# A change to a kernel

A Trainium2 kernel in Tile for eight cores. Each change is traced through the code before it is run; then its result is given, and at the end why.

## The inputs

From the reference program:

~~~python
kernel_name = 'mk_prb_d1_jaxref_r8_40f6f4'
~~~

The reference program's inputs, by name, type and shape, before any split over the cores:

~~~text
L0_attn_x: bfloat16 [2, 1024, 256]
L0_attn_Wq: bfloat16 [256, 256]
L0_attn_Wk: bfloat16 [64, 256]
L0_attn_Wv: bfloat16 [64, 256]
L0_attn_Wo: bfloat16 [256, 256]
L0_ffn_router_w: bfloat16 [256, 8]
L0_ffn_shared_gate: bfloat16 [256, 256]
L0_ffn_shared_up: bfloat16 [256, 256]
L0_ffn_shared_down: bfloat16 [256, 256]
L0_ffn_w_gate: bfloat16 [8, 256, 128]
L0_ffn_w_up: bfloat16 [8, 256, 128]
L0_ffn_w_down: bfloat16 [8, 128, 256]
~~~

## The kernel

This version passes the check below.

~~~python
import math
from contextlib import ExitStack
import numpy as np
import concourse.bass as bass
from concourse import mybir
BF = mybir.dt.bfloat16
F32 = mybir.dt.float32
I32 = mybir.dt.int32
ACT = mybir.ActivationFunctionType
ALU = mybir.AluOpType
AX = mybir.AxisListType
SCALE = 1.0 / math.sqrt(8.0)
EPS = 1e-5
LN_C = math.log(3.2 / math.sqrt(8.0))
NB = 2
SB = 3
FW = 264
VW = 72
MW = 64 + VW
ALL = [list(range(8))]
def input_shard_spec():
    return {"L0_attn_x": ("core_a", ("core_b", "hbm"), None)}
def rope_table():
    inv = 1.0 / 10000.0 ** (np.arange(0, 8, 2, dtype=np.float32) / 8)
    fr = np.outer(np.arange(1024, dtype=np.float32), inv).astype(np.float32)
    emb = np.concatenate([fr, fr], -1).astype(np.float64)
    sin = np.sin(emb)
    sin[:, 0:4] *= -1.0
    t = np.concatenate([np.cos(emb), sin], -1).astype(np.float32)
    return np.ascontiguousarray(t.reshape(8, 128, 16).transpose(1, 0, 2).reshape(128, 128))
def kernel(tc, ins, outs):
    nc = tc.nc
    out = outs[0]
    x = ins["L0_attn_x"]
    tab = nc.inline_tensor(rope_table(), name="rope_tab")
    quarter = nc.sync.partition_id() % 4
    with (
        tc.sbuf_pool(name="cst", bufs=1) as cp,
        tc.sbuf_pool(name="wrk", bufs=2) as wp,
        ExitStack() as pools,
        ExitStack() as stack,
    ):
        first = ExitStack()
        pp = first.enter_context(tc.psum_pool(name="pp", bufs=7))
        pz = first.enter_context(tc.psum_pool(name="pz", bufs=1))
        stack.enter_context(tc.manual_schedule())
        nc.scalar.preload_act_table_set("natural_log_exp_and_others")
        wkv = cp.tile([128, 2, 128], BF, name="wkv")
        wq = cp.tile([128, 2, 256], BF, name="wq")
        nc.scalar.dma_start(out=wq[:], in_=ins["L0_attn_Wq"].rearrange("(c p) f -> p c f", p=128))
        nc.scalar.dma_start(out=wkv[:, 0, :], in_=ins["L0_attn_Wk"].rearrange("o (c f) -> (o c) f", c=2))
        xk = cp.tile([128, 2, 256], BF, name="xk")
        nc.sync.dma_start(out=xk[:], in_=x[0].rearrange("(t p) f -> p t f", p=128))
        cs = cp.tile([128, 2, 16], F32, name="cs")
        nc.sync.dma_start(out=cs[:].rearrange("p t f -> p (t f)"), in_=tab[:, bass.ds(quarter * 32, 32)])
        nc.sync.dma_start(out=wkv[:, 1, :], in_=ins["L0_attn_Wv"].rearrange("o (c f) -> (o c) f", c=2))
        wo = cp.tile([128, 2, 256], BF, name="wo")
        rw = cp.tile([128, 2, 8], BF, name="rw")
        wg = cp.tile([128, 8, 2, 128], BF, name="wg")
        wu = cp.tile([128, 8, 2, 128], BF, name="wu")
        wd = cp.tile([128, 8, 256], BF, name="wd")
        sg = cp.tile([128, 2, 256], BF, name="sg")
        su = cp.tile([128, 2, 256], BF, name="su")
        sd = cp.tile([128, 2, 256], BF, name="sd")
        for w, src in (
            (rw, ins["L0_ffn_router_w"].rearrange("(c p) e -> p c e", p=128)),
            (wo, ins["L0_attn_Wo"].rearrange("(c p) f -> p c f", p=128)),
            (sg, ins["L0_ffn_shared_gate"].rearrange("(p c) f -> p c f", c=2)),
            (su, ins["L0_ffn_shared_up"].rearrange("(p c) f -> p c f", c=2)),
            (wg, ins["L0_ffn_w_gate"].rearrange("e (p c) f -> p e c f", c=2)),
            (wu, ins["L0_ffn_w_up"].rearrange("e (p c) f -> p e c f", c=2)),
            (wd, ins["L0_ffn_w_down"].rearrange("e p f -> p e f")),
            (sd, ins["L0_ffn_shared_down"].rearrange("(c p) f -> p c f", p=128)),
        ):
            nc.sync.dma_start(out=w[:], in_=src)
        idb = cp.tile([128, 128], BF, name="idb")
        nc.gpsimd.memset(idb[:], 0.0)
        nc.gpsimd.affine_select(
            out=idb[:], in_=idb[:], compare_op=ALU.not_equal, fill=1.0, base=0, pattern=[[-1, 128]], channel_multiplier=1
        )
        wz = cp.tile([128, 512], BF, name="wz")
        nc.vector.memset(wz[:], 0.0)
        ones = cp.tile([128, 128], BF, name="ones")
        nc.vector.memset(ones[:], 1.0)
        epst = cp.tile([128, 1], F32, name="epst")
        nc.vector.memset(epst[:], EPS)
        tiny = cp.tile([128, 1], F32, name="tiny")
        nc.vector.memset(tiny[:], 1e-12)
        Kp = cp.tile([128, 8, 2, 4, 32], BF, name="Kp")
        Qp = cp.tile([128, 2, 4, 2, 4, 32], BF, name="Qp")
        Va = cp.tile([128, 8 * VW + 32], BF, name="Va")
        Vv = Va[:, 0 : 8 * VW].rearrange("p (k v) -> p k v", v=VW)
        msg = cp.tile([128, 2, MW], BF, name="msg")
        gath = cp.tile([128, 8, 2, MW], BF, name="gath")
        others = {}
        for eng in (nc.vector, nc.gpsimd):
            p = eng.partition_id()
            others[eng] = [(p // 4) * 4 + (p + i) % 4 for i in range(1, 4)]
        nc.vector.memset(Kp[:].rearrange("p a b c d -> p (a b c d)"), 0.0)
        nc.vector.memset(Qp[:, 0].rearrange("p b c d e -> p (b c d e)"), 0.0)
        nc.vector.memset(Kp[:, :, :, :, 8:9].rearrange("p a b c d -> p (a b c) d"), -1.0)
        nc.gpsimd.memset(msg[:].rearrange("p k v -> p (k v)"), 1.0)
        nc.gpsimd.memset(Va[:, 8 * VW :], 0.0)
        nc.gpsimd.memset(Qp[:, 1].rearrange("p b c d e -> p (b c d e)"), 0.0)
        fin = [cp.tile([128, 256], BF, name="fin0"), cp.tile([128, FW], BF, name="fin1")]
        nc.gpsimd.memset(fin[1][:, 256:FW], 0.0)
        WT = cp.tile([128, 2, 384], BF, name="WT")
        ws = cp.tile([128, 384], F32, name="ws")
        wj = cp.tile([128, 128], F32, name="wj")
        wsq = cp.tile([128, 1], F32, name="wsq")
        bm = cp.tile([128, 8], F32, name="bm")
        bmw = cp.tile([128, 8], BF, name="bmw")
        kss = cp.tile([128, 8], F32, name="kss")
        stats = cp.tile([128, 2, 6], F32, name="stats")
        mv = cp.tile([128, 2, 2], F32, name="mv")
        lnv = cp.tile([128, 2, 1], F32, name="lnv")
        rstd = cp.tile([128, 2, 1], F32, name="rstd")
        negm = cp.tile([128, 2, 1], F32, name="negm")
        sbias = cp.tile([128, 2, 1], F32, name="sbias")
        csr = cp.tile([128, 2, 16], F32, name="csr")
        xT = cp.tile([128, 2, 2, 128], BF, name="xT")
        KT = cp.tile([128, 8, 2, 128], BF, name="KT")
        QT = [[cp.tile([128, 4, 512], BF, name=f"QT{t}{h}") for h in range(2)] for t in range(2)]
        for t in range(2):
            for h in range(2):
                nc.gpsimd.memset(QT[t][h][:].rearrange("p g f -> p (g f)"), 0.0)
        def warm(w, n, cols=512):
            for _ in range(n):
                nc.tensor.matmul(w[:, 0:cols], lhsT=wz[:, 0:128], rhs=wz[:, 0:cols], start=True, stop=True)
        def rope(eng, dsts, src, c, tmp):
            shape = list(src.shape)
            cc = c[:, :, 0:8].unsqueeze(2).broadcast_to(shape)
            lo = c[:, :, 8:12].unsqueeze(2).broadcast_to(shape[:3] + [4])
            hi = c[:, :, 12:16].unsqueeze(2).broadcast_to(shape[:3] + [4])
            eng.tensor_tensor(tmp[0], src, cc, ALU.mult)
            eng.tensor_tensor(tmp[1][:, :, :, 0:4], src[:, :, :, 4:8], lo, ALU.mult)
            eng.tensor_tensor(tmp[1][:, :, :, 4:8], src[:, :, :, 0:4], hi, ALU.mult)
            for d in dsts:
                eng.tensor_tensor(d, tmp[0], tmp[1], ALU.add)
        own = [cp.tile([128, 384], F32, name=f"own{t}") for t in range(2)]
        def own_project(po, t, c0, c1):
            for ic in range(2):
                nc.tensor.matmul(po[:, 0 : c1 - c0], lhsT=xT[:, t, ic, :], rhs=WT[:, ic, c0:c1], start=ic == 0, stop=ic == 1)
        def own_center(po, o, t, c0, c1):
            nc.vector.scalar_tensor_tensor(own[t][:, c0:c1], ws[:, c0:c1], negm[:, t, :], po[:, c0 - o : c1 - o], ALU.mult, ALU.add)
        def k_slots(k0, n):
            return Kp[:, k0 : k0 + n].rearrange("p k h g s -> p k (h g) s")[:, :, :, 0:8]
        def k_rope(eng, t):
            tk = wp.tile([128, 2, 1, 8, 8], F32, name="tk")
            m = msg[:, t : t + 1, 0:64].rearrange("p k (j d) -> p k j d", d=8)
            s = own[t][:, 128:192].rearrange("p (k j d) -> p k j d", k=1, d=8)
            rope(eng, [k_slots(t, 1), m], s, csr[:, t : t + 1, :], [tk[:, 0], tk[:, 1]])
        def v_scale(t):
            v = msg[:, t, 64:MW].rearrange("p (j s) -> p j s", s=9)[:, :, 0:8]
            nc.vector.tensor_scalar(v, own[t][:, 192:256].rearrange("p (j d) -> p j d", d=8), rstd[:, t, :], None, ALU.mult)
        def k_transpose(pt, k0, n):
            for k in range(n):
                for h in range(2):
                    nc.tensor.transpose(pt[:, k, h, :], Kp[:, k0 + k, h].rearrange("p g s -> p (g s)"), idb[:])
        def k_trans(k0, n=2):
            pt = pm.tile([128, n, 2, 128], BF, name="ptk", tag="m")
            k_transpose(pt, k0, n)
            nc.vector.tensor_copy(KT[:, k0 : k0 + n].rearrange("p k h t -> p (k h t)"), pt[:].rearrange("p k h t -> p (k h t)"))
        lnp = {}
        def q_src(t, h):
            return own[t][:, h * 256 : h * 256 + 128]
        def q_log(t, h):
            sq = wp.tile([128, 16, 8], F32, name="sq")
            s3 = q_src(t, h).rearrange("p (h d) -> p h d", d=8)
            nc.vector.tensor_tensor(sq[:], s3, s3, ALU.mult)
            q2 = wp.tile([128, 16], F32, name="q2")
            nc.vector.tensor_reduce(q2[:], sq[:], AX.X, ALU.add)
            pr = wp.tile([128, 4, 4], F32, name="pr")
            nc.vector.tensor_tensor(
                pr[:], q2[:].rearrange("p (j r) -> p j r", r=4), kss[:, h * 4 : h * 4 + 4].unsqueeze(2).broadcast_to([128, 4, 4]), ALU.mult
            )
            lnp[t, h] = wp.tile([128, 4, 4], F32, name="lnp", bufs=4)
            nc.scalar.activation(lnp[t, h][:], pr[:], ACT.Ln, bias=tiny[:])
        def q_dst(t, h):
            return Qp[:, t, :, h].rearrange("p r g s -> p g r s")
        def q_exp(t, h):
            nc.scalar.activation(q_dst(t, h)[:, :, :, 8], lnp[t, h][:], ACT.Exp, bias=sbias[:, t, :], scale=0.5)
        def q_rope(t, h):
            tq = wp.tile([128, 2, 4, 4, 8], F32, name="tq")
            c = csr[:, t : t + 1, :].broadcast_to([128, 4, 16])
            rope(nc.vector, [q_dst(t, h)[:, :, :, 0:8]], q_src(t, h).rearrange("p (j r d) -> p j r d", r=4, d=8), c, [tq[:, 0], tq[:, 1]])
        def q_trans(t, h):
            pt = pm.tile([128, 4, 128], BF, name="ptq", tag="m")
            for r in range(4):
                nc.tensor.transpose(pt[:, r, :], Qp[:, t, r, h].rearrange("p g s -> p (g s)"), idb[:])
            q = wp.tile([128, 4, 128], BF, name="qall")
            nc.vector.tensor_copy(q[:], pt[:])
            for g in range(4):
                gs = slice(32 * g, 32 * g + 32)
                nc.sync.dma_start(out=QT[t][h][gs, g, :], in_=q[gs].rearrange("p r q -> p (r q)"))
        Q0, K, V, Q1 = (0, 128), (128, 192), (192, 256), (256, 384)
        zt = pz.tile([128, 512], F32, name="zt")
        def bank(name, dtype=F32):
            return pp.tile([128, 512 if dtype == F32 else 1024], dtype, name=name, tag="b")
        def wq_copy(eng, oc, pt, o):
            eng(WT[:, :, oc * 256 : oc * 256 + 128], pt[:, o : o + 256].rearrange("p (c o) -> p c o", c=2))
        def wkv_copy(eng, n, pt, o):
            eng(WT[:, :, 128 + n * 64 : 192 + n * 64], pt[:, o : o + 128].rearrange("p (o c) -> p c o", c=2))
        def wq_transpose(oc, pt, o):
            for ic in range(2):
                nc.tensor.transpose(pt[:, o + ic * 128 : o + ic * 128 + 128], wq[:, oc, ic * 128 : ic * 128 + 128], idb[:])
        def w_sums(pt, c0, c1):
            for ic in range(2):
                nc.tensor.matmul(pt[:, 0 : c1 - c0], lhsT=ones[:], rhs=WT[:, ic, c0:c1], start=ic == 0, stop=ic == 1)
        pwk, pwq = bank("pwk", BF), bank("pwq", BF)
        px = [bank("px0", BF), bank("px1", BF)]
        pws = bank("pws")
        po = [bank("po0"), bank("po1")]
        warm(zt, 5)
        for ic in range(2):
            nc.tensor.transpose(px[0][:, ic * 128 : ic * 128 + 128], xk[:, 0, ic * 128 : ic * 128 + 128], idb[:])
        nc.vector.tensor_reduce(bm[:], idb[:].rearrange("p (g d) -> p g d", d=16), AX.X, ALU.add)
        nc.vector.bn_stats(stats[:, 0, :], xk[:, 0])
        nc.vector.bn_aggr(mv[:, 0, :], stats[:, 0, :])
        nc.scalar.copy(xT[:, 0].rearrange("p a b -> p (a b)"), px[0][:, 0:256])
        warm(zt, 1, 256)
        wq_transpose(0, pwq, 0)
        wq_copy(nc.vector.tensor_copy, 0, pwq, 0)
        warm(zt, 1, 256)
        nc.tensor.transpose(pwk[:, 0:128], wkv[:, 0, :], idb[:])
        wkv_copy(nc.scalar.copy, 0, pwk, 0)
        nc.scalar.activation(wj[:], wkv[:, 0, :], ACT.Square, accum_out=wsq[:])
        for ic in range(2):
            nc.tensor.transpose(px[1][:, ic * 128 : ic * 128 + 128], xk[:, 1, ic * 128 : ic * 128 + 128], idb[:])
        w_sums(pws, 0, 192)
        own_project(po[0], 0, 0, 192)
        nc.vector.bn_stats(stats[:, 1, :], xk[:, 1])
        nc.vector.bn_aggr(mv[:, 1, :], stats[:, 1, :])
        nc.vector.tensor_scalar(negm[:], mv[:, :, 0:1], -1.0, None, ALU.mult)
        nc.scalar.activation(lnv[:], mv[:, :, 1:2], ACT.Ln, bias=epst[:])
        nc.scalar.activation(rstd[:], lnv[:], ACT.Exp, scale=-0.5)
        nc.scalar.copy(xT[:, 1].rearrange("p a b -> p (a b)"), px[1][:, 0:256])
        nc.vector.tensor_scalar(bmw[:], bm[:], wsq[:], None, ALU.mult)
        pwv = bank("pwv", BF)
        pws2 = bank("pws2")
        nc.tensor.transpose(pwv[:, 256:384], wkv[:, 1, :], idb[:])
        wq_transpose(1, pwv, 0)
        nc.tensor.matmul(pws2[:, 192:200], lhsT=ones[:], rhs=bmw[:], start=True, stop=True)
        nc.vector.tensor_copy(ws[:, 0:192], pws[:, 0:192])
        own_center(po[0], 0, 0, *Q0)
        own_center(po[0], 0, 0, *K)
        nc.vector.tensor_tensor(csr[:], cs[:], rstd[:].broadcast_to([128, 2, 16]), ALU.mult)
        k_rope(nc.gpsimd, 0)
        nc.vector.tensor_copy(kss[:], pws2[:, 192:200])
        q_log(0, 0)
        nc.vector.tensor_scalar(sbias[:], lnv[:], -0.5, LN_C, ALU.mult, ALU.add)
        own_project(po[1], 1, 0, 192)
        own_center(po[1], 0, 1, *K)
        k_rope(nc.gpsimd, 1)
        wkv_copy(nc.scalar.copy, 1, pwv, 256)
        wq_copy(nc.scalar.copy, 1, pwv, 0)
        q_exp(0, 0)
        q_rope(0, 0)
        w_sums(pws2, 192, 384)
        pob = [bank("po0b"), bank("po1b")]
        for t in range(2):
            own_project(pob[t], t, 192, 384)
        warm(zt, 6, 256)
        pk0, pq = bank("pk0", BF), [bank("pqa", BF), bank("pqb", BF)]
        for h in range(2):
            nc.tensor.transpose(pk0[:, h * 128 : h * 128 + 128], Kp[:, 0, h].rearrange("p g s -> p (g s)"), idb[:])
        nc.scalar.copy(KT[:, 0].rearrange("p h t -> p (h t)"), pk0[:, 0:256])
        for b in range(2):
            for r in range(4):
                nc.tensor.transpose(pq[b][:, r * 128 : r * 128 + 128], Qp[:, 0, r, 0].rearrange("p g s -> p (g s)"), idb[:])
        nc.vector.tensor_copy(ws[:, 192:384], pws2[:, 0:192])
        for g in range(4):
            gs = slice(32 * g, 32 * g + 32)
            (nc.vector.tensor_copy if g % 2 == 0 else nc.scalar.copy)(QT[0][0][gs, g, :], pq[g % 2][gs, 0:512])
        for t in range(2):
            own_center(pob[t], 192, t, *V)
            v_scale(t)
        own_center(pob[0], 192, 0, *Q1)
        own_center(pob[1], 192, 1, *Q1)
        own_center(po[1], 0, 1, *Q0)
        first.close()
        psc = pools.enter_context(tc.psum_pool(name="psc", bufs=SB, reuse_waits="tile"))
        pacc = pools.enter_context(tc.psum_pool(name="pacc", bufs=1, reuse_waits="tile"))
        pm = pools.enter_context(tc.psum_pool(name="pm", bufs=1, reuse_waits="tile"))
        with tc.collective(replica_groups=ALL, shared_outs=[gath[:]], sems=1) as cc:
            (recv,) = cc.sems
            inc = cc.remote_dma_broadcast_einops(
                gath[:].rearrange("p r k f -> p r (k f)"), msg[:].rearrange("p k f -> p (k f)"), remote_sem=recv, repeat="R p f -> S p R f"
            )
            cc.wait_inc(recv, inc, acquire=[gath[:]])
        nc.gpsimd.tensor_copy(Vv[:, 0:2], msg[:, :, 64:MW])
        def unpack_k():
            for i, s in enumerate(others[nc.vector]):
                k0 = 2 + 2 * i
                src = gath[:, bass.ds(s, 1), :, 0:64].rearrange("p o k (j d) -> p (o k) j d", d=8)
                nc.vector.tensor_copy(k_slots(k0, 2), src)
        def unpack_v():
            for i, s in enumerate(others[nc.gpsimd]):
                k0 = 2 + 2 * i
                nc.gpsimd.tensor_copy(Vv[:, k0 : k0 + 2], gath[:, bass.ds(s, 1), :, 64:MW].rearrange("p o k f -> p (o k) f"))
        wsr = cp.tile([128, 8], F32, name="wsr")
        res = cp.tile([128, 2, 256], F32, name="res")
        xn = cp.tile([128, 2, 256], BF, name="xn")
        xnT = cp.tile([128, 2, 256], BF, name="xnT")
        comb = cp.tile([128, 2, 8], BF, name="comb")
        cb = cp.tile([128, 8, 256], BF, name="cb")
        hT = cp.tile([128, 10, 256], BF, name="hT")
        WoT = cp.tile([128, 2, 256], BF, name="WoT")
        def ffn_prep():
            for t in range(2):
                nc.vector.tensor_scalar(xn[:, t, :], xk[:, t, :], negm[:, t, :], rstd[:, t, :], ALU.add, ALU.mult)
            pt = pm.tile([128, 2, 2, 128], BF, name="ptx", tag="m")
            for ic in range(2):
                for t in range(2):
                    nc.tensor.transpose(pt[:, ic, t, :], xn[:, t].rearrange("p (f c) -> p c f", c=2)[:, ic, :], idb[:])
            nc.vector.tensor_copy(xnT[:].rearrange("p a b -> p (a b)"), pt[:].rearrange("p a b c -> p (a b c)"))
        def router():
            pr = pm.tile([128, 3, 8], F32, name="prt", tag="m")
            for ic in range(2):
                nc.tensor.matmul(pr[:, 2, :], lhsT=ones[:], rhs=rw[:, ic, :], start=ic == 0, stop=ic == 1)
            for t in range(2):
                for ic in range(2):
                    nc.tensor.matmul(pr[:, t, :], lhsT=xT[:, t, ic, :], rhs=rw[:, ic, :], start=ic == 0, stop=ic == 1)
            nc.vector.tensor_copy(wsr[:], pr[:, 2, :])
            lg = wp.tile([128, 2, 8], F32, name="lg")
            for t in range(2):
                nc.vector.scalar_tensor_tensor(lg[:, t], wsr[:], negm[:, t, :], pr[:, t, :], ALU.mult, ALU.add)
            nc.vector.tensor_tensor(lg[:], lg[:], rstd[:].broadcast_to([128, 2, 8]), ALU.mult)
            m8 = wp.tile([128, 2, 8], F32, name="m8")
            for t in range(2):
                nc.vector.max(m8[:, t], lg[:, t])
            dl = wp.tile([128, 2, 8], F32, name="dl")
            nc.vector.tensor_tensor(dl[:], lg[:], m8[:, :, 0:1].broadcast_to([128, 2, 8]), ALU.subtract)
            pe = wp.tile([128, 2, 8], F32, name="pe")
            nc.scalar.activation(pe[:], dl[:], ACT.Exp)
            mk = wp.tile([128, 2, 8], F32, name="mk")
            for t in range(2):
                nc.vector.tensor_scalar(mk[:, t], lg[:, t], m8[:, t, 1:2], 0.5, ALU.is_ge, ALU.mult)
            return pe, mk
        routed = []
        def router_b():
            pe, mk = routed.pop()
            sm = wp.tile([128, 2], F32, name="sm")
            nc.vector.tensor_reduce(sm[:], pe[:], AX.X, ALU.add)
            rs = wp.tile([128, 2], F32, name="rs")
            nc.vector.reciprocal(rs[:], sm[:])
            for t in range(2):
                nc.vector.scalar_tensor_tensor(comb[:, t, :], pe[:, t], rs[:, t : t + 1], mk[:, t], ALU.mult, ALU.mult)
        def ffn_comb(b0):
            pc = pm.tile([128, 2, 256], F32, name="pc", tag="m")
            for b in range(2):
                for t in range(2):
                    e = b0 + b
                    nc.tensor.matmul(
                        pc[:, b, t * 128 : t * 128 + 128], lhsT=comb[:, t, e : e + 1].broadcast_to([128, 128]), rhs=idb[:], start=True, stop=True
                    )
            nc.vector.tensor_copy(cb[:, b0 : b0 + 2], pc[:])
        def ffn_block(b):
            pg = pm.tile([128, 2, 256], F32, name="pg", tag="m")
            for n, (w, s) in enumerate(((wg, sg), (wu, su))):
                for ic in range(2):
                    l = w[:, b, ic, :] if b < 8 else s[:, ic, (b - 8) * 128 : (b - 8) * 128 + 128]
                    nc.tensor.matmul(pg[:, n, :], lhsT=l, rhs=xnT[:, ic, :], start=ic == 0, stop=ic == 1)
            th = wp.tile([128, 256], F32, name="th")
            nc.scalar.activation(th[:], pg[:, 0, :], ACT.Tanh, scale=0.5)
            a = wp.tile([128, 256], F32, name="ag")
            nc.vector.scalar_tensor_tensor(a[:], th[:], 1.0, pg[:, 0, :], ALU.add, ALU.mult)
            if b >= 8:
                nc.vector.scalar_tensor_tensor(hT[:, b, :], a[:], 0.5, pg[:, 1, :], ALU.mult, ALU.mult)
                return
            h = wp.tile([128, 256], F32, name="hh")
            nc.vector.tensor_tensor(h[:], a[:], pg[:, 1, :], ALU.mult)
            nc.gpsimd.tensor_tensor(hT[:, b, :], h[:], cb[:, b, :], ALU.mult)
        def ffn_down(t):
            py = pm.tile([128, 256], F32, name="py", tag="m")
            for b in range(10):
                w = wd[:, b, :] if b < 8 else sd[:, b - 8, :]
                nc.tensor.matmul(py[:], lhsT=hT[:, b, t * 128 : t * 128 + 128], rhs=w, start=b == 0, stop=b == 9)
            nc.vector.tensor_tensor(res[:, t, :], py[:], xk[:, t, :], ALU.add)
        def wo_prep():
            pt = pm.tile([128, 2, 2, 128], BF, name="ptw", tag="m")
            for fc in range(2):
                for oc in range(2):
                    nc.tensor.transpose(pt[:, fc, oc, :], wo[:, oc, fc * 128 : fc * 128 + 128], idb[:])
            nc.vector.tensor_copy(WoT[:].rearrange("p a b -> p (a b)"), pt[:].rearrange("p a b c -> p (a b c)"))
        units = [(0, 0), (0, 1), (1, 0), (1, 1)]
        aT = cp.tile([128, 2, 2, 128], BF, name="aT")
        good = cp.tile([128, 4, 16], BF, name="good")
        state = {}
        def finish_a(u, acc, last):
            ab = wp.tile([128, 4, 128], BF, name="ab")
            f = acc[:].rearrange("p (r q) -> p r q", r=4)
            nc.vector.tensor_copy(ab[:], f)
            state[u] = ab
        def finish_b(u, check):
            ab = state[u]
            pt = pm.tile([128, 4, 4, 32], BF, name="pta", tag="m")
            for r in range(4):
                nc.tensor.transpose(pt[:, r].rearrange("p g s -> p (g s)"), ab[:, r, :], idb[:])
            sums = wp.tile([128, 4, 4], F32, name="sums")
            nc.vector.tensor_copy(sums[:], pt[:, :, :, 8])
            rd = wp.tile([128, 4, 4], F32, name="rd")
            nc.vector.reciprocal(rd[:], sums[:])
            at = wp.tile([128, 4, 4, 8], BF, name="at")
            nc.vector.tensor_tensor(
                at[:].rearrange("p g r d -> p r g d"), pt[:, :, :, 0:8], rd[:].unsqueeze(3).broadcast_to([128, 4, 4, 8]), ALU.mult
            )
            state[u] = at
            if check:
                low = wp.tile([128, 16], F32, name="low")
                sf = sums[:].rearrange("p a b -> p (a b)")
                nc.gpsimd.tensor_scalar(low[:], sf, 1e-30, None, ALU.is_ge)
                high = wp.tile([128, 16], F32, name="high")
                nc.gpsimd.tensor_scalar(high[:], sf, 1e30, None, ALU.is_le)
                nc.gpsimd.tensor_tensor(good[:, u, :], low[:], high[:], ALU.mult)
        def finish_c(u):
            t, h = units[u]
            p2 = pm.tile([128, 128], BF, name="pta2", tag="m")
            nc.tensor.transpose(p2[:], state.pop(u)[:].rearrange("p g r d -> p (g r d)"), idb[:])
            nc.vector.tensor_copy(aT[:, t, h, :], p2[:])
        def flag():
            pf = pm.tile([128, 64], F32, name="pf", tag="m")
            nc.tensor.matmul(pf[:], lhsT=ones[:], rhs=good[:].rearrange("p a b -> p (a b)"), start=True, stop=True)
            gm = wp.tile([128, 1], F32, name="gm")
            nc.vector.tensor_reduce(gm[:], pf[:], AX.X, ALU.min)
            nc.vector.tensor_scalar(fin[1][:, 256:257], gm[:], 127.5, None, ALU.is_lt)
        def project(t):
            po = pm.tile([128, 256], F32, name="pop", tag="m")
            for h in range(2):
                nc.tensor.matmul(po[:], lhsT=aT[:, t, h, :], rhs=WoT[:, h, :], start=h == 0, stop=h == 1)
            nc.vector.tensor_tensor(fin[t][:, 0:256], po[:], res[:, t, :], ALU.add)
        def send(t, every):
            with tc.collective(replica_groups=ALL, shared_outs=[every[:]], sems=1) as cc:
                (recv,) = cc.sems
                inc = cc.remote_dma_broadcast_einops(every[:], fin[t][:], remote_sem=recv, repeat="R p f -> S p R f")
                cc.wait_inc(recv, inc, acquire=[every[:]])
            o = out[:, :, :].flatten().rearrange("(r t p f) -> t p r f", t=2, p=128, f=256)[t]
            for b in range(2):
                (nc.sync if b == 0 or t == 0 else nc.scalar).dma_start(out=o[:, 4 * b : 4 * b + 4], in_=every[:, 4 * b : 4 * b + 4, 0:256])
        def attention(extra):
            acc = {}
            pbuf = {}
            def chunk(m, i, hooks):
                u, kt = divmod(m, 8)
                t, h = units[u]
                s = psc.tile([128, NB, 512], F32, name="s", tag="sc")
                for n in range(2):
                    g = 2 * i + n
                    nc.tensor.matmul(
                        s[:, n, :],
                        lhsT=KT[:, kt, h, :],
                        rhs=QT[t][h][:, g, :],
                        start=True,
                        stop=True,
                    )
                for f in hooks:
                    f()
                p = wp.tile([128, NB, 512], BF, name="pexp", bufs=6)
                nc.scalar.activation(p[:].rearrange("p a b -> p (a b)"), s[:].rearrange("p a b -> p (a b)"), ACT.Exp, scale=SCALE)
                pbuf[m, i] = p
            def pv(m):
                u, kt = divmod(m, 8)
                t, h = units[u]
                if kt == 0:
                    acc[u] = pacc.tile([128, 512], F32, name="acc", tag="acc")
                for g in range(4):
                    c = kt * VW + (4 * h + g) * 9
                    nc.tensor.matmul(
                        acc[u][32 * g : 32 * g + 32, :],
                        lhsT=Va[:, c : c + 32],
                        rhs=pbuf[m, g // 2][:, g % 2, :],
                        start=kt == 0,
                        stop=kt == 7,
                        tile_position=(0, 32 * g),
                    )
                if kt == 7:
                    finish_a(u, acc.pop(u), u == 3)
            for m in range(32):
                for i, pos in enumerate("ab"):
                    chunk(m, i, extra.get((m, pos + "0"), ()))
                    for f in extra.get((m, pos), ()):
                        f()
                if m:
                    pv(m - 1)
            pv(31)
        every = [cp.tile([128, 8, 256], BF, name="every0"), cp.tile([128, 8, FW], BF, name="every1")]
        extra = {}
        def add(m, pos, *fs):
            extra.setdefault((m, pos), []).extend(fs)
        def each(f, *args):
            return [lambda a=a: f(*a) for a in args]
        k_trans(1, 1)
        add(0, "a", unpack_k, unpack_v)
        add(1, "a", *each(k_trans, (2,)))
        add(1, "b", *each(k_trans, (4,)))
        add(2, "a", *each(k_trans, (6,)))
        add(2, "b", *each(q_log, (0, 1)))
        add(3, "a", *each(q_exp, (0, 1)), *each(q_rope, (0, 1)))
        add(3, "b", *each(q_log, (1, 0), (1, 1)))
        add(4, "a", *each(q_trans, (0, 1)), *each(q_exp, (1, 0), (1, 1)))
        add(4, "b", ffn_prep)
        add(5, "a", wo_prep)
        add(5, "b", lambda: routed.append(router()))
        add(6, "a", router_b)
        add(6, "b", *each(q_rope, (1, 0)))
        add(7, "a", *each(ffn_comb, (0,)))
        add(7, "b", *each(ffn_comb, (2,)))
        add(8, "a", *each(ffn_comb, (4,)))
        add(8, "b", *each(ffn_comb, (6,)))
        for i, m in enumerate((6, 9, 11, 13, 15, 17, 19, 21, 23, 25)):
            add(m, "a0", *each(ffn_block, ((i + 8) % 10,)))
        add(10, "a", *each(finish_b, (0, True)))
        add(10, "b", *each(q_rope, (1, 1)))
        add(12, "a", *each(finish_c, (0,)))
        add(12, "b", *each(q_trans, (1, 0)))
        add(14, "a", *each(q_trans, (1, 1)))
        add(18, "a", *each(finish_b, (1, True)))
        add(20, "a", *each(finish_c, (1,)))
        add(26, "a", *each(finish_b, (2, True)))
        add(26, "b", *each(ffn_down, (0,)))
        add(27, "a", *each(finish_c, (2,)))
        add(27, "b", *each(ffn_down, (1,)))
        add(28, "b", *each(project, (0,)), *each(send, (0, every[0])))
        attention(extra)
        finish_b(3, True)
        finish_c(3)
        project(1)
        flag()
        send(1, every[1])
        stack.close()
        bad = cp.tile([1, 1], I32, name="bad")
        nc.vector.tensor_reduce(bad[:], every[1][0:1, :, 256:257], AX.XY, ALU.max)
        redo = nc.values_load(bad[0:1, 0:1], min_val=0, max_val=1)
        with tc.If(redo > 0):
            for t in range(2):
                for h in range(2):
                    for g in range(4):
                        for r in range(4):
                            s = psc.tile([128, NB, 512], F32, name="smax", tag="sc")
                            for n in range(2):
                                nc.tensor.matmul(
                                    s[:, n, :],
                                    lhsT=QT[t][h][32 * g : 32 * g + 8, g, r * 128 : r * 128 + 128],
                                    rhs=KT[32 * g : 32 * g + 8, 4 * n : 4 * n + 4, h, :],
                                    start=True,
                                    stop=True,
                                )
                            nc.vector.tensor_reduce(Qp[:, t, r, h, g, 8:9], s[:, 0:2].rearrange("p a b -> p (a b)"), AX.X, ALU.max)
                for h in range(2):
                    q_trans(t, h)
            redo_extra = {}
            for u in range(3):
                redo_extra[8 * u + 9, "b"] = [lambda u=u: (finish_b(u, False), finish_c(u))]
            attention(redo_extra)
            finish_b(3, False)
            finish_c(3)
            for t in range(2):
                project(t)
                send(t, every[t])
~~~

## The check

Each version is built for the chip and then run in the instruction-level simulator with its race detector on. The run must end, and the outputs must be finite and agree with the reference within bounds. A version can fail by a data race, a semaphore race, a deadlock, NaN or inf, wrong values, a read of memory that it has not written, or a refusal by the build. The simulator fills memory that was never written with NaN and refuses most reads of bytes that still belong to an earlier tile. Tile gives a tile its slot at its first write; tiles of one tag take their slots in the order in which the code first writes them, while other ready work may be reordered; a deadlock over slots is found when the kernel is built.

## Change 1, to the kernel above

~~~diff
--- before.py
+++ after.py
@@ -11,7 +11,7 @@
 AX = mybir.AxisListType
 SCALE = 1.0 / math.sqrt(8.0)
 EPS = 1e-5
-LN_C = math.log(3.2 / math.sqrt(8.0))
+SHIFT2 = 3.2 * 3.2 / 8.0
 NB = 2
 SB = 3
 FW = 264
@@ -44,7 +44,7 @@
         pp = first.enter_context(tc.psum_pool(name="pp", bufs=7))
         pz = first.enter_context(tc.psum_pool(name="pz", bufs=1))
         stack.enter_context(tc.manual_schedule())
-        nc.scalar.preload_act_table_set("natural_log_exp_and_others")
+        nc.scalar.preload_act_table_set("exp_and_others")
         wkv = cp.tile([128, 2, 128], BF, name="wkv")
         wq = cp.tile([128, 2, 256], BF, name="wq")
         nc.scalar.dma_start(out=wq[:], in_=ins["L0_attn_Wq"].rearrange("(c p) f -> p c f", p=128))
@@ -82,10 +82,6 @@
         nc.vector.memset(wz[:], 0.0)
         ones = cp.tile([128, 128], BF, name="ones")
         nc.vector.memset(ones[:], 1.0)
-        epst = cp.tile([128, 1], F32, name="epst")
-        nc.vector.memset(epst[:], EPS)
-        tiny = cp.tile([128, 1], F32, name="tiny")
-        nc.vector.memset(tiny[:], 1e-12)
         Kp = cp.tile([128, 8, 2, 4, 32], BF, name="Kp")
         Qp = cp.tile([128, 2, 4, 2, 4, 32], BF, name="Qp")
         Va = cp.tile([128, 8 * VW + 32], BF, name="Va")
@@ -101,7 +97,6 @@
         nc.vector.memset(Kp[:, :, :, :, 8:9].rearrange("p a b c d -> p (a b c) d"), -1.0)
         nc.gpsimd.memset(msg[:].rearrange("p k v -> p (k v)"), 1.0)
         nc.gpsimd.memset(Va[:, 8 * VW :], 0.0)
-        nc.gpsimd.memset(Qp[:, 1].rearrange("p b c d e -> p (b c d e)"), 0.0)
         fin = [cp.tile([128, 256], BF, name="fin0"), cp.tile([128, FW], BF, name="fin1")]
         nc.gpsimd.memset(fin[1][:, 256:FW], 0.0)
         WT = cp.tile([128, 2, 384], BF, name="WT")
@@ -113,17 +108,14 @@
         kss = cp.tile([128, 8], F32, name="kss")
         stats = cp.tile([128, 2, 6], F32, name="stats")
         mv = cp.tile([128, 2, 2], F32, name="mv")
-        lnv = cp.tile([128, 2, 1], F32, name="lnv")
         rstd = cp.tile([128, 2, 1], F32, name="rstd")
         negm = cp.tile([128, 2, 1], F32, name="negm")
-        sbias = cp.tile([128, 2, 1], F32, name="sbias")
+        rst2 = cp.tile([128, 2, 1], F32, name="rst2")
         csr = cp.tile([128, 2, 16], F32, name="csr")
         xT = cp.tile([128, 2, 2, 128], BF, name="xT")
         KT = cp.tile([128, 8, 2, 128], BF, name="KT")
         QT = [[cp.tile([128, 4, 512], BF, name=f"QT{t}{h}") for h in range(2)] for t in range(2)]
-        for t in range(2):
-            for h in range(2):
-                nc.gpsimd.memset(QT[t][h][:].rearrange("p g f -> p (g f)"), 0.0)
+        nc.gpsimd.memset(QT[0][0][:].rearrange("p g f -> p (g f)"), 0.0)
         def warm(w, n, cols=512):
             for _ in range(n):
                 nc.tensor.matmul(w[:, 0:cols], lhsT=wz[:, 0:128], rhs=wz[:, 0:cols], start=True, stop=True)
@@ -161,10 +153,11 @@
             pt = pm.tile([128, n, 2, 128], BF, name="ptk", tag="m")
             k_transpose(pt, k0, n)
             nc.vector.tensor_copy(KT[:, k0 : k0 + n].rearrange("p k h t -> p (k h t)"), pt[:].rearrange("p k h t -> p (k h t)"))
-        lnp = {}
         def q_src(t, h):
             return own[t][:, h * 256 : h * 256 + 128]
-        def q_log(t, h):
+        def q_dst(t, h):
+            return Qp[:, t, :, h].rearrange("p r g s -> p g r s")
+        def q_shift(t, h):
             sq = wp.tile([128, 16, 8], F32, name="sq")
             s3 = q_src(t, h).rearrange("p (h d) -> p h d", d=8)
             nc.vector.tensor_tensor(sq[:], s3, s3, ALU.mult)
@@ -174,12 +167,7 @@
             nc.vector.tensor_tensor(
                 pr[:], q2[:].rearrange("p (j r) -> p j r", r=4), kss[:, h * 4 : h * 4 + 4].unsqueeze(2).broadcast_to([128, 4, 4]), ALU.mult
             )
-            lnp[t, h] = wp.tile([128, 4, 4], F32, name="lnp", bufs=4)
-            nc.scalar.activation(lnp[t, h][:], pr[:], ACT.Ln, bias=tiny[:])
-        def q_dst(t, h):
-            return Qp[:, t, :, h].rearrange("p r g s -> p g r s")
-        def q_exp(t, h):
-            nc.scalar.activation(q_dst(t, h)[:, :, :, 8], lnp[t, h][:], ACT.Exp, bias=sbias[:, t, :], scale=0.5)
+            nc.gpsimd.tensor_scalar(q_dst(t, h)[:, :, :, 8], pr[:], rst2[:, t, :], 0.5, ALU.mult, ALU.pow)
         def q_rope(t, h):
             tq = wp.tile([128, 2, 4, 4, 8], F32, name="tq")
             c = csr[:, t : t + 1, :].broadcast_to([128, 4, 16])
@@ -232,8 +220,7 @@
         nc.vector.bn_stats(stats[:, 1, :], xk[:, 1])
         nc.vector.bn_aggr(mv[:, 1, :], stats[:, 1, :])
         nc.vector.tensor_scalar(negm[:], mv[:, :, 0:1], -1.0, None, ALU.mult)
-        nc.scalar.activation(lnv[:], mv[:, :, 1:2], ACT.Ln, bias=epst[:])
-        nc.scalar.activation(rstd[:], lnv[:], ACT.Exp, scale=-0.5)
+        nc.gpsimd.tensor_scalar(rstd[:], mv[:, :, 1:2], EPS, -0.5, ALU.add, ALU.pow)
         nc.scalar.copy(xT[:, 1].rearrange("p a b -> p (a b)"), px[1][:, 0:256])
         nc.vector.tensor_scalar(bmw[:], bm[:], wsq[:], None, ALU.mult)
         pwv = bank("pwv", BF)
@@ -246,15 +233,14 @@
         own_center(po[0], 0, 0, *K)
         nc.vector.tensor_tensor(csr[:], cs[:], rstd[:].broadcast_to([128, 2, 16]), ALU.mult)
         k_rope(nc.gpsimd, 0)
+        nc.vector.scalar_tensor_tensor(rst2[:], rstd[:], SHIFT2, rstd[:], ALU.mult, ALU.mult)
         nc.vector.tensor_copy(kss[:], pws2[:, 192:200])
-        q_log(0, 0)
-        nc.vector.tensor_scalar(sbias[:], lnv[:], -0.5, LN_C, ALU.mult, ALU.add)
+        q_shift(0, 0)
         own_project(po[1], 1, 0, 192)
         own_center(po[1], 0, 1, *K)
         k_rope(nc.gpsimd, 1)
         wkv_copy(nc.scalar.copy, 1, pwv, 256)
         wq_copy(nc.scalar.copy, 1, pwv, 0)
-        q_exp(0, 0)
         q_rope(0, 0)
         w_sums(pws2, 192, 384)
         pob = [bank("po0b"), bank("po1b")]
@@ -289,6 +275,11 @@
             )
             cc.wait_inc(recv, inc, acquire=[gath[:]])
         nc.gpsimd.tensor_copy(Vv[:, 0:2], msg[:, :, 64:MW])
+        def clear():
+            nc.gpsimd.memset(QT[0][1][:].rearrange("p g f -> p (g f)"), 0.0)
+            nc.gpsimd.memset(Qp[:, 1].rearrange("p b c d e -> p (b c d e)"), 0.0)
+            for h in range(2):
+                nc.gpsimd.memset(QT[1][h][:].rearrange("p g f -> p (g f)"), 0.0)
         def unpack_k():
             for i, s in enumerate(others[nc.vector]):
                 k0 = 2 + 2 * i
@@ -490,14 +481,14 @@
         def each(f, *args):
             return [lambda a=a: f(*a) for a in args]
         k_trans(1, 1)
-        add(0, "a", unpack_k, unpack_v)
+        add(0, "a", unpack_k, unpack_v, clear)
         add(1, "a", *each(k_trans, (2,)))
         add(1, "b", *each(k_trans, (4,)))
         add(2, "a", *each(k_trans, (6,)))
-        add(2, "b", *each(q_log, (0, 1)))
-        add(3, "a", *each(q_exp, (0, 1)), *each(q_rope, (0, 1)))
-        add(3, "b", *each(q_log, (1, 0), (1, 1)))
-        add(4, "a", *each(q_trans, (0, 1)), *each(q_exp, (1, 0), (1, 1)))
+        add(2, "b", *each(q_shift, (0, 1)))
+        add(3, "a", *each(q_rope, (0, 1)))
+        add(3, "b", *each(q_shift, (1, 0), (1, 1)))
+        add(4, "a", *each(q_trans, (0, 1)))
         add(4, "b", ffn_prep)
         add(5, "a", wo_prep)
         add(5, "b", lambda: routed.append(router()))
~~~

### Trace

**Step 1, the hunks in order.**
- Constants: `LN_C` goes and `SHIFT2 = 3.2*3.2/8.0` arrives.
- Table set: `natural_log_exp_and_others` becomes `exp_and_others`.
- Tiles `epst`, `tiny`, `lnv`, `sbias` and the `lnp` buffers go. `rst2` [128,2,1] F32 arrives.
- The gpsimd memsets of `Qp[:, 1]` and of three QT tiles leave the prologue. Only that of `QT[0][0]` stays.
- `q_log` and `q_exp` become `q_shift`, which ends in a gpsimd `tensor_scalar` with `pow` into slot 8 of Qp.
- `rstd` comes from gpsimd `(var + EPS) ** -0.5`.
- `rst2` is made on VectorE before `q_shift(0, 0)`.
- `clear` holds the moved memsets and is hooked at (0, "a").
- Hooks at m = 2, 3 and 4 are renamed or dropped.

**Step 2, removed names.** Does anything still read `epst`, `tiny`, `lnv`, `sbias`, `lnp` or `LN_C`? `epst` fed only the Ln of `mv`. `tiny` fed only the Ln in `q_log`. `lnv` fed `rstd` and `sbias`, and `sbias` fed `q_exp`. Every one of those lines is deleted. The redo branch calls `q_trans`, `attention`, `finish_*`, `project` and `send`, none of which names them.

**Step 3, the value of rstd.** The old form was exp(-0.5·ln(var+EPS)) and the new one is (var+EPS)^-0.5, which is the same number. `op0` is add with EPS and `op1` is pow with -0.5, in that order. Input `mv[:, :, 1:2]` is [128,2,1] in SBUF, written for t=0 and t=1 by the two `bn_aggr` lines above. The base is at least EPS, so no NaN arises.

**Step 4, the value of the shift.** The old form was exp(0.5·ln(pr+1e-12) - 0.5·lnv + ln(3.2/√8)), which is √pr · rstd · 3.2/√8. The new `rst2` is rstd · (10.24/8) · rstd = 1.28·rstd². Then (pr · 1.28 · rstd²)^0.5 = √pr · rstd · 1.1314, and 3.2/√8 = 1.1314. They agree. `pr` is a product of a sum of squares and `kss`, a matmul of ones with nonnegative `bmw`, so the base is never negative. A zero base gives 0, which is finite. The shift also cancels in the softmax quotient taken in `finish_b`, so small rounding differences of `pow` matter little.

**Step 5, shape and element order of the write.** `q_dst(t, h)` is `Qp[:, t, :, h]` seen as p g r s. Index 8 gives [128, 4, 4] in (g, r). `pr` is [128, 4 (j), 4 (r)] with j equal to g. The old Exp wrote the same view from the same layout. Output is bf16 in SBUF, slot byte 16, element aligned.

**Step 6, legality on GpSimd.** GpSimd has no PSUM access. Are all operands in SBUF? `mv`, `rstd`, `pr`, `rst2` and `Qp` come from `cp` or `wp`, both SBUF pools. `kss` had already been copied out of `pws2` by VectorE. `rst2[:, t, :]` is a [128,1] F32 scalar beside an immediate, the same mix as the passing `ones`-type compare lines plus a pointer as in `v_scale`. Whether `pow` is accepted on this engine, the Trainium skill does not say; that remains a residual build risk, and no printed line contradicts it.

**Step 7, rst2 before its readers.** `rst2[:]` is written after `csr` and before `q_shift(0, 0)`. It reads `rstd`, produced on GpSimd earlier in the program. Tile records each cross-engine pair, so VectorE waits for `rstd` and GpSimd waits for `rst2`. `csr`, `v_scale`, `xn` and the router read `rstd` later through the same tracking.

**Step 8, a cycle between VectorE and GpSimd?** GpSimd order is: memsets, `rstd`, `k_rope(0)`, pow(0,0), `k_rope(1)`. VectorE order is: negm, bmw, ws copy, centers, `csr`, rst2, kss, sq/q2/pr, center K of t=1, `q_rope(0,0)`. `k_rope(0)` needs csr; pow needs pr; `k_rope(1)` needs the later center. Each need points to an earlier program line, so the graph has no loop. PE's `own_project(po[1], ...)` reads `xT[:, 1]` and WT only.

**Step 9, slots of `sq`, `q2`, `pr`.** Each has bufs=2. Calls run (0,0), (0,1), (1,0), (1,1). The third `pr` reuses slot 0, whose last reader is pow(0,0) on GpSimd, long issued. The fourth waits for pow(0,1), issued at (2,"b"), before (3,"b"). GpSimd at that point depends on `unpack_v` and `clear`, which need only the gather. VectorE's `unpack_k` needs the same gather. No mutual wait appears.

**Step 10, moved memset of `Qp[:, 1]`.** Who writes or reads it before (0,"a")? `q_shift(0,0)`, `q_rope(0,0)` and the pq transposes touch t=0, cleared on VectorE by `Qp[:, 0]`. Accesses for t=1 begin with `q_shift(1, 0)` at (3,"b"), then `q_rope(1,0)` at (6,"b"), `q_rope(1,1)` at (10,"b"), and `q_trans` at (12,"b") and (14,"a"). All follow `clear`. Slots 9 to 31 are therefore zero when transposed, and slot 8 is not erased.

**Step 11, moved QT memsets.** `QT[0][1]` is filled by `q_trans(0, 1)` at (4,"a") and first read at m=8. `QT[1][0]` is filled at (12,"b") and read at m=16. `QT[1][1]` is filled at (14,"a") and read at m=24. The filling DMAs on sync follow the memset in program order and overlap its bytes, so each receives a wait. `QT[0][0]` keeps its prologue memset ahead of the four copies from `pq`, and m=0 reads only that tile. The off-diagonal blocks stay zero.

**Step 12, write of slot 8 against `q_rope`.** `q_rope` writes slots 0 to 7 on VectorE and pow writes slot 8 on GpSimd, disjoint bytes. The pq transposes and `q_trans(0, 1)` read both and wait for both. Hook order at (2,"b"), (3,"a"), (4,"a") is shift, rope, transpose, so slot 8 of (0,1) is set before its read.

**Step 13, table set.** ScalarE now runs Exp, Tanh, Square and copies. The Trainium skill's ScalarE page puts exp and tanh in `exp_and_others`, and says a back-end pass puts a load before any activation that needs one. Square is not named in that list, but it is a cheap function of the 1-ULP group. No Ln remains.

**Step 14, weighing.** The arithmetic is identical, every moved clear precedes its first user, and the waits form no cycle. The riskiest new access is the GpSimd `pow` into slot 8 next to the late `Qp[:, 1]` clear. It is closed by `add(0, "a", unpack_k, unpack_v, clear)` ahead of `add(3, "b", *each(q_shift, (1, 0), (1, 1)))`. The leftover doubt is acceptance of `pow` on GpSimd. The forecast is a pass.

Verdict before the run: it passes the check (chance of passing: 86 in 100).

### Result

The version was refused by the build.

~~~text
AssertionError: tensor_scalar on nc.gpsimd: op0=add and op1=pow must each be one of bypass, add, subtract, mult, max, min, is_equal, is_gt, is_ge, is_le, is_lt, the Pool engine's TENSOR_SCALAR op set (neuron-cc: NCC_IXCG966 "Instruction engine check failed (Pool)"; a bit-vector op pair is a Vector-engine-only form there, NCC_IBIR766). not_equal and the bit-vector ops run on nc.vector.tensor_scalar; divide, pow, mod and abs_max on neither engine's tensor_scalar
~~~

## Why change 1 failed

Another version passed the same check. Against the failing version:

~~~diff
--- before.py
+++ after.py
@@ -82,6 +82,9 @@
         nc.vector.memset(wz[:], 0.0)
         ones = cp.tile([128, 128], BF, name="ones")
         nc.vector.memset(ones[:], 1.0)
+        power = cp.tile([128, 2], F32, name="power")
+        nc.vector.memset(power[:, 0:1], -0.5)
+        nc.vector.memset(power[:, 1:2], 0.5)
         Kp = cp.tile([128, 8, 2, 4, 32], BF, name="Kp")
         Qp = cp.tile([128, 2, 4, 2, 4, 32], BF, name="Qp")
         Va = cp.tile([128, 8 * VW + 32], BF, name="Va")
@@ -167,7 +170,8 @@
             nc.vector.tensor_tensor(
                 pr[:], q2[:].rearrange("p (j r) -> p j r", r=4), kss[:, h * 4 : h * 4 + 4].unsqueeze(2).broadcast_to([128, 4, 4]), ALU.mult
             )
-            nc.gpsimd.tensor_scalar(q_dst(t, h)[:, :, :, 8], pr[:], rst2[:, t, :], 0.5, ALU.mult, ALU.pow)
+            nc.vector.tensor_scalar(pr[:], pr[:], rst2[:, t, :], None, ALU.mult)
+            nc.gpsimd.tensor_tensor(q_dst(t, h)[:, :, :, 8], pr[:], power[:, 1:2].unsqueeze(1).broadcast_to([128, 4, 4]), ALU.pow)
         def q_rope(t, h):
             tq = wp.tile([128, 2, 4, 4, 8], F32, name="tq")
             c = csr[:, t : t + 1, :].broadcast_to([128, 4, 16])
@@ -220,7 +224,8 @@
         nc.vector.bn_stats(stats[:, 1, :], xk[:, 1])
         nc.vector.bn_aggr(mv[:, 1, :], stats[:, 1, :])
         nc.vector.tensor_scalar(negm[:], mv[:, :, 0:1], -1.0, None, ALU.mult)
-        nc.gpsimd.tensor_scalar(rstd[:], mv[:, :, 1:2], EPS, -0.5, ALU.add, ALU.pow)
+        nc.gpsimd.tensor_scalar(rstd[:], mv[:, :, 1:2], EPS, None, ALU.add)
+        nc.gpsimd.tensor_tensor(rstd[:], rstd[:], power[:, 0:1].unsqueeze(1).broadcast_to([128, 2, 1]), ALU.pow)
         nc.scalar.copy(xT[:, 1].rearrange("p a b -> p (a b)"), px[1][:, 0:256])
         nc.vector.tensor_scalar(bmw[:], bm[:], wsq[:], None, ALU.mult)
         pwv = bank("pwv", BF)
~~~

The message names a `tensor_scalar` on `nc.gpsimd` with `op0=add` and `op1=pow`. That is the new line `nc.gpsimd.tensor_scalar(rstd[:], mv[:, :, 1:2], EPS, -0.5, ALU.add, ALU.pow)`. The rule comes from the message: both operations must be in the Pool engine's TENSOR_SCALAR set, which holds add and mult but not pow. The builder stops at this line because it is traced first.

The call in `q_shift`, `nc.gpsimd.tensor_scalar(q_dst(t, h)[:, :, :, 8], pr[:], rst2[:, t, :], 0.5, ALU.mult, ALU.pow)`, breaks the same rule and is first reached later, at `q_shift(0, 0)`. Moving either call to VectorE would not help, since the message says pow runs on neither engine's `tensor_scalar`.

The repair cures both. The add stays a Pool `tensor_scalar` with a single legal operation, and the multiplication by `rst2` becomes a VectorE `tensor_scalar`. Each pow becomes a GpSimd `tensor_tensor` whose exponent is a broadcast column of `power`, filled with -0.5 and 0.5 by two memsets before any use. That version passed the check, so the build accepts pow in that form, and the arithmetic is unchanged.

On a chip. The build refuses this version, so no program exists and nothing reaches a chip.

The trace in hindsight. Step 6 met the fault and let it go: "Whether `pow` is accepted on this engine, the Trainium skill does not say; that remains a residual build risk, and no printed line contradicts it." An open question was taken as leave. No `pow` stands anywhere in the passing kernel. Its `nc.gpsimd.tensor_scalar` calls use only `is_ge` and `is_le`, each with `None` as second scalar and no second operation, so nothing printed vouched for the new pair. Step 6 also named a precedent loosely: "the passing `ones`-type compare lines" do not exist. The only `tensor_scalar` compares on GpSimd are the two on `sums` in `finish_b`, and neither takes a pointer scalar.

Step 14 called acceptance of `pow` "the leftover doubt" and still forecast a pass. Step 4's arithmetic holds: 3.2·3.2/8 is 1.28, and its root is 1.1314, equal to 3.2/√8. Step 9 says the pow was "long issued" to clear the slot of `pr`; issue does not free a slot, and Tile's wait on that reader does. This does not touch the refusal.

To carry over. When a change moves a function off ScalarE into a `tensor_scalar`, check each operation against the set that instruction allows on that engine. For `pow` neither `nc.gpsimd.tensor_scalar` nor `nc.vector.tensor_scalar` takes it, while the passing version uses `nc.gpsimd.tensor_tensor`.
